# A change to a kernel

A Trainium2 kernel in raw Bass. Each change is traced through the code before it is run; then its result is given, and at the end why.

## The inputs

From the reference program:

~~~python
kernel_name = 'mk_conv_seq_d2_conv_nhwc128_r4_410a8e'
~~~

The reference program's inputs, by name, type and shape:

~~~text
x: float32 [1, 128, 128, 32]
L0_conv_ln1_w: float32 [32]
L0_conv_ln1_b: float32 [32]
L0_conv_left1: float32 [32, 32]
L0_conv_left2: float32 [32, 32]
L0_conv_right1: float32 [32, 32]
L0_conv_right2: float32 [32, 32]
L0_conv_ln2_w: float32 [32]
L0_conv_ln2_b: float32 [32]
L0_conv_out_w: float32 [32, 32]
L0_conv_gate: float32 [32, 32]
L1_conv_W_left: float32 [32, 32]
L1_conv_b_left: float32 [32]
L1_conv_W_right: float32 [32, 32]
L1_conv_b_right: float32 [32]
L1_conv_W_gate: float32 [32, 32]
L1_conv_b_gate: float32 [32]
L1_conv_W_eq: float32 [32, 32]
L1_conv_b_eq: float32 [32]
L1_conv_W_out: float32 [32, 32]
L1_conv_b_out: float32 [32]
L1_conv_ln_scale: float32 [32]
L1_conv_ln_bias: float32 [32]
~~~

## The kernel

This version passes the check below.

~~~python
import concourse.bass as bass
from concourse import mybir
from contextlib import ExitStack
P = 128
CH = 32
GRP = P // CH
CHUNKS = 8
SPC = P // CHUNKS
COLS = SPC * CH
BLK = COLS // P
EPS = 1e-5
MATS = ["left1", "right1", "left2", "right2", "gate0", "out0", "wleft", "weq", "wgate", "wright", "wout"]
VECS = ["ln1_w", "ln1_b", "ln2_w", "ln2_b", "b_left", "b_eq", "b_right", "b_gate"]
ROWS = ["ln_scale", "ln_bias", "b_out"]
SUMS1 = [(0, 1), (1, 2), (2, 3), (3, 4), (4, 6), (6, 8)]
ROOTS1 = [(0, 1), (1, 2), (2, 3), (3, 4), (4, 8)]
OWN_CENTRE = 1
ROOTS3 = [(0, 4), (4, 6), (6, 7), (7, 8)]
FINAL_AT = {8: [0, 1], 9: [2, 3]}
POOL_SQ = 5
def pair_layers(nc, x, weights, rows, out):
    fp32, bf16 = mybir.dt.float32, mybir.dt.bfloat16
    ALU, ACT, AX = mybir.AluOpType, mybir.ActivationFunctionType, mybir.AxisListType
    x_tok_dram = x[0].rearrange("s r c -> r s c")
    out_tok_dram = out[0].rearrange("s r c -> r s c")
    n_w = weights.shape[1]
    with ExitStack() as ctx:
        def sb(name, shape, dt=fp32):
            return ctx.enter_context(nc.sbuf_tensor(name, shape, dt))
        def sem(name):
            return ctx.enter_context(nc.semaphore(name))
        w_rep = sb("w_rep", [P, n_w])
        row_rep = sb("row_rep", [P, len(ROWS), CH])
        mask = sb("mask", [P, GRP, CH])
        ident = sb("ident", [P, P])
        center_blk = sb("center_blk", [P, P])
        lr_blk = sb("lr_blk", [P, GRP, 4, CH])
        gate0_blk = sb("gate0_blk", [P, P])
        out0_raw_blk = sb("out0_raw_blk", [P, P])
        out0_scaled = sb("out0_scaled", [P, CH])
        out0_blk = sb("out0_blk", [P, P])
        q_bias = sb("q_bias", [P, 1])
        leq = sb("leq", [P, CH])
        leq_blk = sb("leq_blk", [P, P])
        leq_bias = sb("leq_bias", [P, 1])
        gate1_blk = sb("gate1_blk", [P, P])
        right_blk = sb("right_blk", [P, P])
        right_bias = sb("right_bias", [P, 1])
        wout_mean = sb("wout_mean", [P, 1])
        wout_c = sb("wout_c", [P, CH])
        wout_blk = sb("wout_blk", [P, P])
        bo_mean = sb("bo_mean", [P, 1])
        bo_c = sb("bo_c", [P, 3, CH])
        bo_part = sb("bo_part", [P, 3, CH], bf16)
        bo_rows = sb("bo_rows", [P, SPC, CH], bf16)
        ones_rows = sb("ones_rows", [P, P], bf16)
        x_tok = sb("x_tok", [P, P, CH])
        xc = sb("xc", [P, P, CH])
        sq = sb("sq", [P, P, CH])
        xnT = sb("xnT", [P, CHUNKS, COLS])
        sig_lr = sb("sig_lr", [P, 3, 2 * COLS // 2])
        lr = sb("lr", [P, 2 * CH, P])
        p_sb = sb("p_sb", [P, CH, P])
        p_sq = sb("p_sq", [P, CH, P])
        acc_p = sb("acc_p", [P, 4, P])
        acc_q = sb("acc_q", [P, 2, 4, P])
        gT = sb("gT", [P, CHUNKS, COLS])
        st = sb("st", [P, 3, P])
        mean = sb("mean", [P, 2, P])
        std = sb("std", [P, 3, P])
        rstd = sb("rstd", [P, 3, P])
        eps = sb("eps", [P, 1])
        t_tok = sb("t_tok", [P, 2, SPC, CH])
        tT = sb("tT", [P, 2, COLS])
        u = sb("u", [P, 2, COLS])
        x1T = sb("x1T", [P, 3, COLS])
        x1_sum = sb("x1_sum", [P, CHUNKS, BLK])
        rsum = sb("rsum", [P, CHUNKS, BLK])
        sig1 = sb("sig1", [P, 2, COLS])
        o_a = sb("o_a", [P, 2, COLS])
        oT = sb("oT", [P, 2, COLS])
        y = lr[:, 0:CH, :].rearrange("p f s -> p (f s)").rearrange("p (s c) -> p s c", c=CH)
        yn = lr[:, CH:2 * CH, :].rearrange("p f s -> p (f s)").rearrange("p (s c) -> p s c", c=CH)
        bank = ctx.enter_context(nc.psum_tensor("bank", [P, 8, COLS], fp32))
        def vec(name):
            i = len(MATS) * CH + VECS.index(name)
            return w_rep[:, i:i + 1]
        def mat(name):
            i = MATS.index(name) * CH
            return w_rep[:, i:i + CH]
        x_in = [sem(f"x_in{c}") for c in range(CHUNKS)]
        w_in, r_in, x_out = sem("w_in"), sem("r_in"), sem("x_out")
        zeroed, consts, blks, dvw, wstep = sem("zeroed"), sem("consts"), sem("blks"), sem("dvw"), sem("wstep")
        ctr_ready, oscaled, wprod, out0_ready = sem("ctr_ready"), sem("oscaled"), sem("wprod"), sem("out0_ready")
        mean1, centred1_pool, centred1, squared1 = sem("mean1"), sem("centred1_pool"), sem("centred1"), sem("squared1")
        var1, root1, rstd1, xn_ready, xn_pool = sem("var1"), sem("root1"), sem("rstd1"), sem("xn_ready"), sem("xn_pool")
        lr_blk_ready = sem("lr_blk_ready")
        step, eps_set, warm = sem("step"), sem("eps_set"), sem("warm")
        xnT_ps, xnT_ready = sem("xnT_ps"), sem("xnT_ready")
        lr_ps, lr_sig, lr_ready = sem("lr_ps"), sem("lr_sig"), sem("lr_ready")
        tri_ps, p_ready, psq_ready = sem("tri_ps"), sem("p_ready"), sem("psq_ready")
        accq_pool, var2, root2, rstd2 = sem("accq_pool"), sem("var2"), sem("root2"), sem("rstd2")
        pool_step = sem("pool_step")
        g_ps, g_ready = sem("g_ps"), sem("g_ready")
        t0_ready, t_ready, tT_ps, tT_ready = sem("t0_ready"), sem("t_ready"), sem("tT_ps"), sem("tT_ready")
        q_ps, xT_ps, u_ready, x1_ready = sem("q_ps"), sem("xT_ps"), sem("u_ready"), sem("x1_ready")
        rs_ps, rs_ready, l_ps, g1_ps, sig1_ready = (
            sem("rs_ps"), sem("rs_ready"), sem("l_ps"), sem("g1_ps"), sem("sig1_ready"))
        oa_ready, oT_ready = sem("oa_ready"), sem("oT_ready")
        y_ps, y_ready, ysq_ready, yn_ready = sem("y_ps"), sem("y_ready"), sem("ysq_ready"), sem("yn_ready")
        var3, root3, rstd3 = sem("var3"), sem("root3"), sem("rstd3")
        scaled, final = sem("scaled"), sem("final")
        TT, Q, XT, L, G, RS, Y = 0, 1, 2, 3, 4, 5, 6
        block = ctx.enter_context(nc.Block())
        @block.sync
        def _(sp):
            for c in range(CHUNKS):
                sp.dma_start(x_tok[:, c * SPC:(c + 1) * SPC, :],
                             x_tok_dram[:, c * SPC:(c + 1) * SPC, :]).then_inc(x_in[c], 16)
            for c in range(CHUNKS):
                sp.wait_ge(final, c + 1)
                sp.dma_start(out_tok_dram[:, c * SPC:(c + 1) * SPC, :],
                             sq[:, c * SPC:(c + 1) * SPC, :]).then_inc(x_out, 16)
            sp.wait_ge(x_out, 16 * CHUNKS)
        @block.gpsimd
        def _(pool):
            nc.gpsimd.memset(mask[:], 0.0).then_inc(zeroed, 1)
            nc.gpsimd.memset(ident[:], 0.0).then_inc(zeroed, 1)
            nc.gpsimd.memset(ones_rows[:], 0.0).then_inc(zeroed, 1)
            pool.wait_ge(zeroed, 3)
            nc.gpsimd.affine_select(out=ident[:], in_=ident[:], compare_op=ALU.not_equal, fill=1.0,
                                    base=0, pattern=[[-1, P]], channel_multiplier=1).then_inc(consts, 1)
            for g in range(GRP):
                pool.wait_ge(consts, 1 + g)
                nc.gpsimd.memset(mask[g * CH:(g + 1) * CH, g, :], 1.0).then_inc(consts, 1)
            for i in range(3):
                pool.wait_ge(consts, 5 + i)
                nc.gpsimd.memset(ones_rows[i * CH:i * CH + 1, :], 1.0).then_inc(consts, 1)
            pool.wait_ge(consts, 8)
            nc.gpsimd.memset(bo_rows[3 * CH:P], 0.0).then_inc(consts, 1)
            def center(b):
                lo, hi = SUMS1[b][0] * SPC, SUMS1[b][1] * SPC
                pool.wait_ge(mean1, b + 1 - OWN_CENTRE)
                nc.gpsimd.tensor_tensor(xc[:, lo:hi, :], x_tok[:, lo:hi, :],
                                        mean[:, 0:1, lo:hi].rearrange("p a s -> p s a").to_broadcast([P, hi - lo, CH]),
                                        ALU.subtract).then_inc(centred1_pool, 1)
            def normalise1(c):
                s = slice(c * SPC, (c + 1) * SPC)
                pool.wait_ge(rstd1, next(n for n, (lo, hi) in enumerate(ROOTS1) if lo <= c < hi) + 1)
                nc.gpsimd.tensor_tensor(xc[:, s, :], xc[:, s, :],
                                        rstd[:, 0:1, s].rearrange("p a s -> p s a").to_broadcast([P, SPC, CH]),
                                        ALU.mult).then_inc(xn_pool, 1)
            def block_diagonal(dst, src):
                nc.gpsimd.tensor_tensor(dst.rearrange("p (g c) -> p g c", g=GRP),
                                        src.rearrange("p (a c) -> p a c", a=1).to_broadcast([P, GRP, CH]),
                                        mask[:], ALU.mult).then_inc(blks, 1)
            pool.wait_ge(consts, 9)
            pool.wait_ge(w_in, 16)
            nc.gpsimd.tensor_scalar(out0_scaled[:], mat("out0"), vec("ln2_w"), None, ALU.mult).then_inc(oscaled, 1)
            block_diagonal(out0_raw_blk[:], mat("out0"))
            nc.gpsimd.tensor_tensor(lr_blk[:],
                                    w_rep[:, 0:4 * CH].rearrange("p (a m c) -> p a m c", a=1, m=4)
                                    .to_broadcast([P, GRP, 4, CH]),
                                    mask[:].rearrange("p g (a c) -> p g a c", a=1).to_broadcast([P, GRP, 4, CH]),
                                    ALU.mult).then_inc(lr_blk_ready, 1)
            center(1)
            center(2)
            normalise1(1)
            center(3)
            normalise1(2)
            center(4)
            normalise1(3)
            center(5)
            block_diagonal(gate0_blk[:], mat("gate0"))
            nc.gpsimd.tensor_tensor(leq[:], mat("wleft"), mat("weq"), ALU.add).then_inc(pool_step, 1)
            nc.gpsimd.tensor_tensor(leq_bias[:], vec("b_left"), vec("b_eq"), ALU.add).then_inc(pool_step, 1)
            nc.gpsimd.tensor_scalar(right_bias[:], vec("b_right"), float(P), None, ALU.mult).then_inc(pool_step, 1)
            for c in range(4, CHUNKS):
                normalise1(c)
            pool.wait_ge(pool_step, 3)
            block_diagonal(leq_blk[:], leq[:])
            block_diagonal(gate1_blk[:], mat("wgate"))
            block_diagonal(right_blk[:], mat("wright"))
            pool.wait_ge(dvw, 1)
            block_diagonal(wout_blk[:], wout_c[:])
            for b in range(1, POOL_SQ):
                pool.wait_ge(psq_ready, b + 1)
                if b > 1:
                    pool.wait_ge(pool_step, 3 + b - 1)
                prev = p_sq[:, 0:4, :] if b == 1 else acc_q[:, 0]
                nc.gpsimd.tensor_tensor(acc_q[:, 0], prev, p_sq[:, 4 * b:4 * b + 4, :],
                                        ALU.add).then_inc(pool_step if b < POOL_SQ - 1 else accq_pool, 1)
            def normalise2(c):
                s = slice(c * SPC, (c + 1) * SPC)
                pool.wait_ge(rstd2, 1 if c < 2 else 2)
                if c >= 2:
                    pool.wait_ge(tT_ps, c - 1)
                nc.gpsimd.tensor_tensor(t_tok[:, c % 2], p_sb[:, :, s].rearrange("p e s -> p s e"),
                                        rstd[:, 1:2, s].rearrange("p a s -> p s a").to_broadcast([P, SPC, CH]),
                                        ALU.mult).then_inc(t_ready, 1)
            def times_right(c):
                pool.wait_ge(oa_ready, c + 1)
                pool.wait_ge(rs_ready, c + 1)
                if c >= 2:
                    pool.wait_ge(y_ps, c - 1)
                nc.gpsimd.tensor_tensor(oT[:, c % 2].rearrange("p (b k) -> p b k", b=BLK),
                                        o_a[:, c % 2].rearrange("p (b k) -> p b k", b=BLK),
                                        rsum[:, c:c + 1, :].rearrange("p a b -> p b a").to_broadcast([P, BLK, P]),
                                        ALU.mult).then_inc(oT_ready, 1)
            def bias3(c):
                s = slice(c * SPC, (c + 1) * SPC)
                pool.wait_ge(scaled, c + 1)
                nc.gpsimd.tensor_tensor(sq[:, s, :], yn[:, s, :], row_rep[:, 1:2, :].to_broadcast([P, SPC, CH]),
                                        ALU.add).then_inc(final, 1)
            pool.wait_ge(r_in, 16)
            normalise2(1)
            for i in range(CHUNKS + 2):
                if i >= 2:
                    times_right(i - 2)
                if i + 2 < CHUNKS:
                    normalise2(i + 2)
                for c in FINAL_AT.get(i, []):
                    bias3(c)
            for c in range(4, CHUNKS):
                bias3(c)
        @block.scalar
        def _(act):
            act.dma_start(w_rep[:], weights.rearrange("(a p) n -> a p n", a=1).to_broadcast([GRP, CH, n_w])
                          ).then_inc(w_in, 16)
            act.dma_start(row_rep[:], rows.rearrange("(a v) c -> a v c", a=1).to_broadcast([P, len(ROWS), CH])
                          ).then_inc(r_in, 16)
            def square1(b):
                lo, hi = SUMS1[b][0] * SPC, SUMS1[b][1] * SPC
                if b < OWN_CENTRE:
                    act.wait_ge(centred1, b + 1)
                else:
                    act.wait_ge(centred1_pool, b + 1 - OWN_CENTRE)
                nc.scalar.activation(sq[:, lo:hi, :], xc[:, lo:hi, :], ACT.Square).then_inc(squared1, 1)
            def root(layer, chunks, done):
                lo, hi = chunks[0] * SPC, chunks[1] * SPC
                nc.scalar.activation(std[:, layer, lo:hi], st[:, layer, lo:hi], ACT.Sqrt, scale=1.0 / CH,
                                     bias=eps[:]).then_inc(done, 1)
            def root1_of(b):
                act.wait_ge(var1, 6 if b == len(ROOTS1) - 1 else b + 1)
                root(0, ROOTS1[b], root1)
            def affine1(c):
                act.wait_ge(xnT_ps, c + 1)
                nc.scalar.activation(xnT[:, c], bank[:, c % 2], ACT.Identity, bias=vec("ln1_b"),
                                     scale=vec("ln1_w")).then_inc(xnT_ready, 1)
            def sigmoid_lr(c, h):
                j = 2 * c + h
                act.wait_ge(lr_ps, j + 1)
                if j >= 3:
                    act.wait_ge(lr_ready, j - 2)
                lo = 2 + 2 * (j % 3)
                src = bank[:, lo:lo + 2].rearrange("p b (s f) -> p (b s) f", f=4 * CH)
                nc.scalar.activation(sig_lr[:, j % 3].rearrange("p (s f) -> p s f", f=2 * CH),
                                     src[:, :, 0:2 * CH], ACT.Sigmoid).then_inc(lr_sig, 1)
            act.wait_ge(eps_set, 1)
            nc.scalar.activation(std[:, 0, 0:1], eps[:], ACT.Sqrt).then_inc(warm, 1)
            act.wait_ge(warm, 1)
            square1(0)
            root1_of(0)
            act.wait_ge(w_in, 16)
            affine1(0)
            square1(1)
            root1_of(1)
            square1(2)
            affine1(1)
            root1_of(2)
            square1(3)
            root1_of(3)
            square1(4)
            for c in range(CHUNKS):
                for h in range(2):
                    sigmoid_lr(c, h)
                if c + 2 < CHUNKS:
                    affine1(c + 2)
                if c == 0:
                    square1(5)
                if c == 1:
                    root1_of(4)
            for b in range(8):
                act.wait_ge(tri_ps, b + 1)
                src = bank[:, b].rearrange("p (e s) -> p e s", e=4)
                nc.scalar.activation(p_sb[:, 4 * b:4 * b + 4, :], src, ACT.Copy).then_inc(p_ready, 1)
                nc.scalar.activation(p_sq[:, 4 * b:4 * b + 4, :], src, ACT.Square).then_inc(psq_ready, 1)
            for c in range(CHUNKS):
                if c == 4:
                    act.wait_ge(var2, 1)
                    root(1, (0, CHUNKS), root2)
                act.wait_ge(g_ps, c + 1)
                nc.scalar.activation(gT[:, c], bank[:, c], ACT.Sigmoid).then_inc(g_ready, 1)
            def evacuate_tT(c):
                act.wait_ge(tT_ps, c + 1)
                if c >= 2:
                    act.wait_ge(q_ps, c - 1)
                nc.scalar.activation(tT[:, c % 2], bank[:, TT], ACT.Copy).then_inc(tT_ready, 1)
            def right_and_gate(c):
                act.wait_ge(rs_ps, c + 1)
                nc.scalar.activation(rsum[:, c], bank[:, RS, 0:BLK], ACT.Identity,
                                     bias=right_bias[:]).then_inc(rs_ready, 1)
                act.wait_ge(g1_ps, c + 1)
                if c >= 2:
                    act.wait_ge(oa_ready, c - 1)
                nc.scalar.activation(sig1[:, c % 2], bank[:, G], ACT.Sigmoid, bias=vec("b_gate")
                                     ).then_inc(sig1_ready, 1)
            def evacuate_y(c):
                s = slice(c * SPC, (c + 1) * SPC)
                src = bank[:, Y + c % 2].rearrange("p (s c) -> p s c", c=CH)
                act.wait_ge(y_ps, c + 1)
                nc.scalar.activation(sq[:, s, :], src, ACT.Square).then_inc(ysq_ready, 1)
                nc.scalar.activation(y[:, s, :], src, ACT.Copy).then_inc(y_ready, 1)
            def root3_of(b):
                act.wait_ge(var3, ROOTS3[b][1])
                root(2, ROOTS3[b], root3)
            for i in range(CHUNKS + 3):
                if i < CHUNKS:
                    evacuate_tT(i)
                if 0 <= i - 2 < CHUNKS:
                    right_and_gate(i - 2)
                if i == 7:
                    root3_of(0)
                if i == CHUNKS + 1:
                    root3_of(1)
                if 0 <= i - 3 < CHUNKS:
                    evacuate_y(i - 3)
            root3_of(2)
            root3_of(3)
        @block.vector
        def _(dve):
            steps = [0]
            def link(instruction):
                steps[0] += 1
                instruction.then_inc(step, 1)
                dve.wait_ge(step, steps[0])
            def mean_of(b):
                lo, hi = SUMS1[b][0] * SPC, SUMS1[b][1] * SPC
                for c in range(*SUMS1[b]):
                    dve.wait_ge(x_in[c], 16)
                link(nc.vector.tensor_reduce(mean[:, 1, lo:hi], x_tok[:, lo:hi, :], AX.X, ALU.add))
                if b < OWN_CENTRE:
                    sums = mean[:, 1:2, lo:hi].rearrange("p a s -> p s a").to_broadcast([P, hi - lo, CH])
                    nc.vector.scalar_tensor_tensor(out=xc[:, lo:hi, :], in0=sums, scalar=-1.0 / CH,
                                                   in1=x_tok[:, lo:hi, :], op0=ALU.mult, op1=ALU.add
                                                   ).then_inc(centred1, 1)
                else:
                    nc.vector.tensor_scalar(mean[:, 0, lo:hi], mean[:, 1, lo:hi], 1.0 / CH, None,
                                            ALU.mult).then_inc(mean1, 1)
            def variance1(b):
                lo, hi = SUMS1[b][0] * SPC, SUMS1[b][1] * SPC
                dve.wait_ge(squared1, b + 1)
                nc.vector.tensor_reduce(st[:, 0, lo:hi], sq[:, lo:hi, :], AX.X, ALU.add).then_inc(var1, 1)
            def inverse1(b):
                lo, hi = ROOTS1[b][0] * SPC, ROOTS1[b][1] * SPC
                dve.wait_ge(root1, b + 1)
                nc.vector.reciprocal(rstd[:, 0, lo:hi], std[:, 0, lo:hi]).then_inc(rstd1, 1)
                if b < OWN_CENTRE:
                    dve.wait_ge(rstd1, b + 1)
                    nc.vector.tensor_tensor(xc[:, lo:hi, :], xc[:, lo:hi, :],
                                            rstd[:, 0:1, lo:hi].rearrange("p a s -> p s a").to_broadcast([P, SPC, CH]),
                                            ALU.mult).then_inc(xn_ready, 1)
            def multiply_lr(c, h):
                j = 2 * c + h
                s = slice(c * SPC + h * SPC // 2, c * SPC + (h + 1) * SPC // 2)
                lo = 2 + 2 * (j % 3)
                src = bank[:, lo:lo + 2].rearrange("p b (s f) -> p (b s) f", f=4 * CH)
                dve.wait_ge(lr_sig, j + 1)
                nc.vector.tensor_tensor(lr[:, :, s].rearrange("p f s -> p s f"), src[:, :, 2 * CH:4 * CH],
                                        sig_lr[:, j % 3].rearrange("p (s f) -> p s f", f=2 * CH),
                                        ALU.mult).then_inc(lr_ready, 1)
            nc.vector.memset(eps[:], EPS).then_inc(eps_set, 1)
            dve.wait_ge(consts, 5)
            nc.vector.scalar_tensor_tensor(out=center_blk[:], in0=mask[:].rearrange("p g c -> p (g c)"),
                                           scalar=-1.0 / CH, in1=ident[:], op0=ALU.mult,
                                           op1=ALU.add).then_inc(ctr_ready, 1)
            mean_of(0)
            mean_of(1)
            variance1(0)
            inverse1(0)
            dve.wait_ge(wprod, 1)
            nc.vector.tensor_tensor(out0_blk[:].rearrange("p (g c) -> p g c", g=GRP),
                                    bank[:, 7, 0:CH].rearrange("p (a c) -> p a c", a=1).to_broadcast([P, GRP, CH]),
                                    mask[:], ALU.mult).then_inc(out0_ready, 1)
            nc.vector.tensor_copy(q_bias[:], bank[:, 7, CH:CH + 1]).then_inc(out0_ready, 1)
            mean_of(2)
            variance1(1)
            inverse1(1)
            mean_of(3)
            variance1(2)
            inverse1(2)
            mean_of(4)
            variance1(3)
            inverse1(3)
            mean_of(5)
            for c in range(CHUNKS):
                multiply_lr(c, 0)
                multiply_lr(c, 1)
                if c < 2:
                    variance1(4 + c)
                if c == 1:
                    inverse1(4)
                if c == 2:
                    dve.wait_ge(w_in, 16)
                    link(nc.vector.tensor_reduce(wout_mean[:], mat("wout"), AX.X, ALU.add))
                    link(nc.vector.tensor_scalar(wout_mean[:], wout_mean[:], 1.0 / CH, None, ALU.mult))
                    nc.vector.tensor_scalar(wout_c[:], mat("wout"), wout_mean[:], None, ALU.subtract).then_inc(dvw, 1)
                if c == 6:
                    dve.wait_ge(r_in, 16)
                    link(nc.vector.tensor_reduce(bo_mean[:], row_rep[:, 2, :], AX.X, ALU.add))
                    link(nc.vector.tensor_scalar(bo_mean[:], bo_mean[:], 1.0 / CH, None, ALU.mult))
                    link(nc.vector.tensor_scalar(bo_c[:, 0], row_rep[:, 2, :], bo_mean[:], None, ALU.subtract))
                    for i in range(3):
                        link(nc.vector.tensor_copy(bo_part[:, i], bo_c[:, i]))
                        if i < 2:
                            link(nc.vector.tensor_tensor(bo_c[:, i + 1], bo_c[:, i], bo_part[:, i], ALU.subtract))
                    for i in range(3):
                        g = slice(i * CH, (i + 1) * CH)
                        nc.vector.tensor_copy(bo_rows[g], bo_part[g, i:i + 1, :].to_broadcast([CH, SPC, CH])
                                              ).then_inc(dvw, 1)
            for b in range(1, 8):
                dve.wait_ge(p_ready, b + 1)
                prev = p_sb[:, 0:4, :] if b == 1 else acc_p[:]
                link(nc.vector.tensor_tensor(acc_p[:], prev, p_sb[:, 4 * b:4 * b + 4, :], ALU.add))
                if b > POOL_SQ:
                    dve.wait_ge(psq_ready, b + 1)
                    prev = p_sq[:, 4 * POOL_SQ:4 * POOL_SQ + 4, :] if b == POOL_SQ + 1 else acc_q[:, 1]
                    link(nc.vector.tensor_tensor(acc_q[:, 1], prev, p_sq[:, 4 * b:4 * b + 4, :], ALU.add))
            link(nc.vector.tensor_tensor(acc_p[:, 0:2], acc_p[:, 0:2], acc_p[:, 2:4], ALU.add))
            link(nc.vector.tensor_tensor(acc_p[:, 0], acc_p[:, 0], acc_p[:, 1], ALU.add))
            link(nc.vector.tensor_tensor(acc_p[:, 1], acc_p[:, 0], acc_p[:, 0], ALU.mult))
            dve.wait_ge(accq_pool, 1)
            link(nc.vector.tensor_tensor(acc_q[:, 0], acc_q[:, 0], acc_q[:, 1], ALU.add))
            link(nc.vector.tensor_tensor(acc_q[:, 0, 0:2], acc_q[:, 0, 0:2], acc_q[:, 0, 2:4], ALU.add))
            link(nc.vector.tensor_tensor(acc_q[:, 0, 0], acc_q[:, 0, 0], acc_q[:, 0, 1], ALU.add))
            nc.vector.scalar_tensor_tensor(out=st[:, 1], in0=acc_p[:, 1], scalar=-1.0 / CH, in1=acc_q[:, 0, 0],
                                           op0=ALU.mult, op1=ALU.add).then_inc(var2, 1)
            dve.wait_ge(root2, 1)
            two = 2 * SPC
            nc.vector.reciprocal(rstd[:, 1, 0:two], std[:, 1, 0:two]).then_inc(rstd2, 1)
            dve.wait_ge(rstd2, 1)
            nc.vector.tensor_tensor(t_tok[:, 0], p_sb[:, :, 0:SPC].rearrange("p e s -> p s e"),
                                    rstd[:, 1:2, 0:SPC].rearrange("p a s -> p s a").to_broadcast([P, SPC, CH]),
                                    ALU.mult).then_inc(t0_ready, 1)
            nc.vector.reciprocal(rstd[:, 1, two:P], std[:, 1, two:P]).then_inc(rstd2, 1)
            def residual0(c):
                dve.wait_ge(q_ps, c + 1)
                dve.wait_ge(g_ready, c + 1)
                link(nc.vector.scalar_tensor_tensor(out=u[:, c % 2], in0=bank[:, Q], scalar=q_bias[:], in1=gT[:, c],
                                                    op0=ALU.add, op1=ALU.mult))
                dve.wait_ge(xT_ps, c + 1)
                if c >= 3:
                    dve.wait_ge(y_ps, c - 2)
                for j in range(BLK):
                    b = slice(j * P, (j + 1) * P)
                    nc.vector.scalar_tensor_tensor(out=x1T[:, c % 3, b], in0=bank[:, XT, b], scalar=0.0,
                                                   in1=u[:, c % 2, b], op0=ALU.add, op1=ALU.add,
                                                   accum_out=x1_sum[:, c, j:j + 1]).then_inc(x1_ready, 1)
            def gated1(c):
                dve.wait_ge(l_ps, c + 1)
                dve.wait_ge(sig1_ready, c + 1)
                if c >= 2:
                    dve.wait_ge(oT_ready, c - 1)
                nc.vector.scalar_tensor_tensor(out=o_a[:, c % 2], in0=bank[:, L], scalar=leq_bias[:],
                                               in1=sig1[:, c % 2], op0=ALU.add, op1=ALU.mult).then_inc(oa_ready, 1)
            def variance3(c):
                s = slice(c * SPC, (c + 1) * SPC)
                dve.wait_ge(ysq_ready, c + 1)
                nc.vector.tensor_reduce(st[:, 2, s], sq[:, s, :], AX.X, ALU.add).then_inc(var3, 1)
            def inverse3(b):
                lo, hi = ROOTS3[b][0] * SPC, ROOTS3[b][1] * SPC
                dve.wait_ge(root3, b + 1)
                nc.vector.reciprocal(rstd[:, 2, lo:hi], std[:, 2, lo:hi]).then_inc(rstd3, 1)
            def scale3(c):
                s = slice(c * SPC, (c + 1) * SPC)
                dve.wait_ge(rstd3, next(n for n, (lo, hi) in enumerate(ROOTS3) if lo <= c < hi) + 1)
                dve.wait_ge(y_ready, c + 1)
                link(nc.vector.tensor_tensor(yn[:, s, :], y[:, s, :],
                                             rstd[:, 2:3, s].rearrange("p a s -> p s a").to_broadcast([P, SPC, CH]),
                                             ALU.mult))
                nc.vector.tensor_tensor(yn[:, s, :], yn[:, s, :], row_rep[:, 0:1, :].to_broadcast([P, SPC, CH]),
                                        ALU.mult).then_inc(scaled, 1)
            dve.wait_ge(out0_ready, 2)
            for i in range(CHUNKS + 2):
                if 0 <= i - 1 < CHUNKS:
                    residual0(i - 1)
                if 0 <= i - 2 < CHUNKS:
                    gated1(i - 2)
                if 0 <= i - 4 < CHUNKS:
                    variance3(i - 4)
                if i == 7:
                    inverse3(0)
                for c in FINAL_AT.get(i, []):
                    scale3(c)
            inverse3(1)
            variance3(6)
            scale3(4)
            inverse3(2)
            scale3(5)
            variance3(7)
            scale3(6)
            inverse3(3)
            scale3(7)
        @block.tensor
        def _(pe):
            def transpose_xn(c):
                if c < OWN_CENTRE:
                    pe.wait_ge(xn_ready, c + 1)
                else:
                    pe.wait_ge(xn_pool, c + 1 - OWN_CENTRE)
                if c >= 2:
                    pe.wait_ge(xnT_ready, c - 1)
                for j in range(BLK):
                    s = c * SPC + j * GRP
                    last = nc.tensor.transpose(bank[:, c % 2, j * P:(j + 1) * P],
                                               xc[:, s:s + GRP, :].rearrange("p s c -> p (s c)"), ident[:])
                last.then_inc(xnT_ps, 1)
            def project_lr(c):
                pe.wait_ge(xnT_ready, c + 1)
                for h in range(2):
                    j = 2 * c + h
                    if j >= 3:
                        pe.wait_ge(lr_ready, j - 2)
                    for n in range(2):
                        k = 2 * h + n
                        last = nc.tensor.matmul(bank[:, 2 + 2 * (j % 3) + n], xnT[:, c, k * P:(k + 1) * P],
                                                lr_blk[:].rearrange("p g m c -> p (g m c)"), start=True, stop=True)
                    last.then_inc(lr_ps, 1)
            pe.wait_ge(consts, 5)
            pe.wait_ge(ctr_ready, 1)
            pe.wait_ge(oscaled, 1)
            nc.tensor.matmul(bank[:, 7, 0:CH], center_blk[:], out0_scaled[:], start=True, stop=True)
            pe.wait_ge(blks, 1)
            nc.tensor.matmul(bank[:, 7, CH:CH + 1], out0_raw_blk[:], vec("ln2_b"), start=True, stop=True
                             ).then_inc(wprod, 1)
            transpose_xn(0)
            transpose_xn(1)
            pe.wait_ge(lr_blk_ready, 1)
            for c in range(CHUNKS):
                if c == 1:
                    pe.wait_ge(out0_ready, 2)
                project_lr(c)
                if c + 2 < CHUNKS:
                    transpose_xn(c + 2)
            pe.wait_ge(lr_ready, 2 * CHUNKS)
            pe.wait_ge(xnT_ready, CHUNKS)
            for e in range(CH):
                last = nc.tensor.matmul(bank[:, e // 4, (e % 4) * P:(e % 4 + 1) * P], lr[:, e, :], lr[:, CH + e, :],
                                        start=True, stop=True)
                if e % 4 == 3:
                    last.then_inc(tri_ps, 1)
            pe.wait_ge(blks, 2)
            for c in range(CHUNKS):
                pe.wait_ge(psq_ready, c + 1)
                nc.tensor.matmul(bank[:, c], gate0_blk[:], xnT[:, c], start=True, stop=True).then_inc(g_ps, 1)
            def transpose_t(c):
                if c == 0:
                    pe.wait_ge(t0_ready, 1)
                else:
                    pe.wait_ge(t_ready, c)
                pe.wait_ge(tT_ready, c) if c else pe.wait_ge(g_ready, TT + 1)
                for j in range(BLK):
                    last = nc.tensor.transpose(bank[:, TT, j * P:(j + 1) * P],
                                               t_tok[:, c % 2, j * GRP:(j + 1) * GRP, :].rearrange("p s c -> p (s c)"),
                                               ident[:])
                last.then_inc(tT_ps, 1)
            def project_q(c):
                pe.wait_ge(tT_ready, c + 1)
                if c:
                    pe.wait_ge(x1_ready, BLK * c)
                else:
                    pe.wait_ge(g_ready, XT + 1)
                nc.tensor.matmul(bank[:, Q], out0_blk[:], tT[:, c % 2], start=True, stop=True).then_inc(q_ps, 1)
                for j in range(BLK):
                    s = c * SPC + j * GRP
                    last = nc.tensor.transpose(bank[:, XT, j * P:(j + 1) * P],
                                               x_tok[:, s:s + GRP, :].rearrange("p s c -> p (s c)"), ident[:])
                last.then_inc(xT_ps, 1)
            def project_1(c):
                pe.wait_ge(x1_ready, BLK * (c + 1))
                pe.wait_ge(rs_ready, c) if c else pe.wait_ge(g_ready, RS + 1)
                nc.tensor.matmul(bank[:, RS, 0:BLK], right_blk[:], x1_sum[:, c], start=True, stop=True
                                 ).then_inc(rs_ps, 1)
                if c:
                    pe.wait_ge(sig1_ready, c)
                nc.tensor.matmul(bank[:, G], gate1_blk[:], x1T[:, c % 3], start=True, stop=True).then_inc(g1_ps, 1)
                if c:
                    pe.wait_ge(oa_ready, c)
                nc.tensor.matmul(bank[:, L], leq_blk[:], x1T[:, c % 3], start=True, stop=True).then_inc(l_ps, 1)
            def project_y(c):
                b = Y + c % 2
                if c >= 2:
                    pe.wait_ge(y_ready, c - 1)
                elif c == 0:
                    pe.wait_ge(g_ready, CHUNKS)
                nc.tensor.matmul(bank[:, b], ones_rows[:], bo_rows[:].rearrange("p s c -> p (s c)"),
                                 start=True, stop=False, skip_group_check=True)
                for j in range(BLK):
                    k = slice(j * P, (j + 1) * P)
                    nc.tensor.matmul(bank[:, b, k], x1T[:, c % 3, k], center_blk[:], start=False, stop=False,
                                     skip_group_check=True)
                pe.wait_ge(oT_ready, c + 1)
                for j in range(BLK):
                    k = slice(j * P, (j + 1) * P)
                    last = nc.tensor.matmul(bank[:, b, k], oT[:, c % 2, k], wout_blk[:], start=False,
                                            stop=j == BLK - 1, skip_group_check=True)
                last.then_inc(y_ps, 1)
            pe.wait_ge(blks, 6)
            pe.wait_ge(dvw, 4)
            pe.wait_ge(consts, 9)
            for i in range(CHUNKS + 3):
                if i < CHUNKS:
                    transpose_t(i)
                if 0 <= i - 1 < CHUNKS:
                    project_q(i - 1)
                if 0 <= i - 2 < CHUNKS:
                    project_1(i - 2)
                if 0 <= i - 3 < CHUNKS:
                    project_y(i - 3)
def kernel(**inputs):
    import numpy as _np
    import concourse.bacc as _bacc
    from concourse import mybir as _mybir
    from concourse.bass_utils import run_bass_kernel_spmd as _run
    a = {k: _np.asarray(v) for k, v in inputs.items()}
    mats = [a["L0_conv_" + n] for n in ("left1", "right1", "left2", "right2", "gate", "out_w")]
    mats += [a["L1_conv_W_" + n] for n in ("left", "eq", "gate", "right", "out")]
    vecs = [a["L0_conv_" + n] for n in ("ln1_w", "ln1_b", "ln2_w", "ln2_b")]
    vecs += [a["L1_conv_b_" + n] for n in ("left", "eq", "right", "gate")]
    rows = [a["L1_conv_ln_scale"], a["L1_conv_ln_bias"], a["L1_conv_b_out"]]
    arrays = {
        "in_x": _np.ascontiguousarray(a["x"]),
        "in_weights": _np.concatenate(mats + [v[:, None] for v in vecs], axis=1),
        "in_rows": _np.stack(rows),
    }
    nc = _bacc.Bacc("TRN2", target_bir_lowering=False, num_devices=1)
    args = [nc.dram_tensor(n, v.shape, _mybir.dt.from_np(v.dtype), kind="ExternalInput").ap()
            for n, v in arrays.items()]
    args.append(nc.dram_tensor("out", a["x"].shape, _mybir.dt.float32, kind="ExternalOutput").ap())
    pair_layers(nc, *args)
    r = _run(nc, [arrays], core_ids=[0])
    return r.results[0]["out"]
~~~

## The check

Each version is built for the chip and then run in the instruction-level simulator with its race detector on. The run must end, and the outputs must be finite and agree with the reference within bounds. A version can fail by a data race, a semaphore race, a deadlock, NaN or inf, wrong values, a read of memory that it has not written, or a refusal by the build. The simulator fills memory that was never written with NaN and refuses most reads of bytes that still belong to an earlier tile.

## Change 1, to the kernel above

~~~diff
--- before.py
+++ after.py
@@ -12,11 +12,14 @@
 MATS = ["left1", "right1", "left2", "right2", "gate0", "out0", "wleft", "weq", "wgate", "wright", "wout"]
 VECS = ["ln1_w", "ln1_b", "ln2_w", "ln2_b", "b_left", "b_eq", "b_right", "b_gate"]
 ROWS = ["ln_scale", "ln_bias", "b_out"]
-SUMS1 = [(0, 1), (1, 2), (2, 3), (3, 4), (4, 6), (6, 8)]
-ROOTS1 = [(0, 1), (1, 2), (2, 3), (3, 4), (4, 8)]
-OWN_CENTRE = 1
-ROOTS3 = [(0, 4), (4, 6), (6, 7), (7, 8)]
-FINAL_AT = {8: [0, 1], 9: [2, 3]}
+SUMS1 = [(0, 8), (8, 16), (16, 32), (32, 48), (48, 64), (64, 96), (96, 128)]
+ROOTS1 = [(0, 8), (8, 16), (16, 32), (32, 48), (48, 64), (64, 128)]
+TURNS = [(0, 8), (8, 16)] + [(16 * n, 16 * n + 16) for n in range(1, 8)]
+OWN_CENTRE = 2
+ROOTS3 = [(0, 3), (3, 5), (5, 6), (6, 7), (7, 8)]
+def holding(ranges, s):
+    return next(n for n, (lo, hi) in enumerate(ranges) if lo <= s < hi)
+FINAL_AT = {7: [0], 8: [1, 2], 9: [3, 4]}
 POOL_SQ = 5
 def pair_layers(nc, x, weights, rows, out):
     fp32, bf16 = mybir.dt.float32, mybir.dt.bfloat16
@@ -88,7 +91,7 @@
         def mat(name):
             i = MATS.index(name) * CH
             return w_rep[:, i:i + CH]
-        x_in = [sem(f"x_in{c}") for c in range(CHUNKS)]
+        x_in = [sem(f"x_in{b}") for b in range(len(SUMS1))]
         w_in, r_in, x_out = sem("w_in"), sem("r_in"), sem("x_out")
         zeroed, consts, blks, dvw, wstep = sem("zeroed"), sem("consts"), sem("blks"), sem("dvw"), sem("wstep")
         ctr_ready, oscaled, wprod, out0_ready = sem("ctr_ready"), sem("oscaled"), sem("wprod"), sem("out0_ready")
@@ -114,9 +117,8 @@
         block = ctx.enter_context(nc.Block())
         @block.sync
         def _(sp):
-            for c in range(CHUNKS):
-                sp.dma_start(x_tok[:, c * SPC:(c + 1) * SPC, :],
-                             x_tok_dram[:, c * SPC:(c + 1) * SPC, :]).then_inc(x_in[c], 16)
+            for b, (lo, hi) in enumerate(SUMS1):
+                sp.dma_start(x_tok[:, lo:hi, :], x_tok_dram[:, lo:hi, :]).then_inc(x_in[b], 16)
             for c in range(CHUNKS):
                 sp.wait_ge(final, c + 1)
                 sp.dma_start(out_tok_dram[:, c * SPC:(c + 1) * SPC, :],
@@ -139,16 +141,16 @@
             pool.wait_ge(consts, 8)
             nc.gpsimd.memset(bo_rows[3 * CH:P], 0.0).then_inc(consts, 1)
             def center(b):
-                lo, hi = SUMS1[b][0] * SPC, SUMS1[b][1] * SPC
+                lo, hi = SUMS1[b]
                 pool.wait_ge(mean1, b + 1 - OWN_CENTRE)
                 nc.gpsimd.tensor_tensor(xc[:, lo:hi, :], x_tok[:, lo:hi, :],
                                         mean[:, 0:1, lo:hi].rearrange("p a s -> p s a").to_broadcast([P, hi - lo, CH]),
                                         ALU.subtract).then_inc(centred1_pool, 1)
-            def normalise1(c):
-                s = slice(c * SPC, (c + 1) * SPC)
-                pool.wait_ge(rstd1, next(n for n, (lo, hi) in enumerate(ROOTS1) if lo <= c < hi) + 1)
-                nc.gpsimd.tensor_tensor(xc[:, s, :], xc[:, s, :],
-                                        rstd[:, 0:1, s].rearrange("p a s -> p s a").to_broadcast([P, SPC, CH]),
+            def normalise1(n):
+                lo, hi = TURNS[n]
+                pool.wait_ge(rstd1, holding(ROOTS1, lo) + 1)
+                nc.gpsimd.tensor_tensor(xc[:, lo:hi, :], xc[:, lo:hi, :],
+                                        rstd[:, 0:1, lo:hi].rearrange("p a s -> p s a").to_broadcast([P, hi - lo, CH]),
                                         ALU.mult).then_inc(xn_pool, 1)
             def block_diagonal(dst, src):
                 nc.gpsimd.tensor_tensor(dst.rearrange("p (g c) -> p g c", g=GRP),
@@ -163,20 +165,20 @@
                                     .to_broadcast([P, GRP, 4, CH]),
                                     mask[:].rearrange("p g (a c) -> p g a c", a=1).to_broadcast([P, GRP, 4, CH]),
                                     ALU.mult).then_inc(lr_blk_ready, 1)
-            center(1)
             center(2)
-            normalise1(1)
             center(3)
             normalise1(2)
             center(4)
             normalise1(3)
             center(5)
+            normalise1(4)
+            center(6)
             block_diagonal(gate0_blk[:], mat("gate0"))
             nc.gpsimd.tensor_tensor(leq[:], mat("wleft"), mat("weq"), ALU.add).then_inc(pool_step, 1)
             nc.gpsimd.tensor_tensor(leq_bias[:], vec("b_left"), vec("b_eq"), ALU.add).then_inc(pool_step, 1)
             nc.gpsimd.tensor_scalar(right_bias[:], vec("b_right"), float(P), None, ALU.mult).then_inc(pool_step, 1)
-            for c in range(4, CHUNKS):
-                normalise1(c)
+            for n in range(5, len(TURNS)):
+                normalise1(n)
             pool.wait_ge(pool_step, 3)
             block_diagonal(leq_blk[:], leq[:])
             block_diagonal(gate1_blk[:], mat("wgate"))
@@ -221,7 +223,7 @@
                     normalise2(i + 2)
                 for c in FINAL_AT.get(i, []):
                     bias3(c)
-            for c in range(4, CHUNKS):
+            for c in range(5, CHUNKS):
                 bias3(c)
         @block.scalar
         def _(act):
@@ -230,22 +232,24 @@
             act.dma_start(row_rep[:], rows.rearrange("(a v) c -> a v c", a=1).to_broadcast([P, len(ROWS), CH])
                           ).then_inc(r_in, 16)
             def square1(b):
-                lo, hi = SUMS1[b][0] * SPC, SUMS1[b][1] * SPC
+                lo, hi = SUMS1[b]
                 if b < OWN_CENTRE:
                     act.wait_ge(centred1, b + 1)
                 else:
                     act.wait_ge(centred1_pool, b + 1 - OWN_CENTRE)
                 nc.scalar.activation(sq[:, lo:hi, :], xc[:, lo:hi, :], ACT.Square).then_inc(squared1, 1)
-            def root(layer, chunks, done):
-                lo, hi = chunks[0] * SPC, chunks[1] * SPC
+            def root(layer, lo, hi, done):
                 nc.scalar.activation(std[:, layer, lo:hi], st[:, layer, lo:hi], ACT.Sqrt, scale=1.0 / CH,
                                      bias=eps[:]).then_inc(done, 1)
             def root1_of(b):
-                act.wait_ge(var1, 6 if b == len(ROOTS1) - 1 else b + 1)
-                root(0, ROOTS1[b], root1)
-            def affine1(c):
-                act.wait_ge(xnT_ps, c + 1)
-                nc.scalar.activation(xnT[:, c], bank[:, c % 2], ACT.Identity, bias=vec("ln1_b"),
+                lo, hi = ROOTS1[b]
+                act.wait_ge(var1, holding(SUMS1, hi - 1) + 1)
+                root(0, lo, hi, root1)
+            def affine1(n):
+                lo, hi = TURNS[n]
+                c, cols = lo // SPC, slice(lo % SPC * CH, ((hi - 1) % SPC + 1) * CH)
+                act.wait_ge(xnT_ps, n + 1)
+                nc.scalar.activation(xnT[:, c, cols], bank[:, n % 2, cols], ACT.Identity, bias=vec("ln1_b"),
                                      scale=vec("ln1_w")).then_inc(xnT_ready, 1)
             def sigmoid_lr(c, h):
                 j = 2 * c + h
@@ -261,25 +265,30 @@
             act.wait_ge(warm, 1)
             square1(0)
             root1_of(0)
+            square1(1)
+            root1_of(1)
             act.wait_ge(w_in, 16)
             affine1(0)
-            square1(1)
-            root1_of(1)
+            affine1(1)
             square1(2)
-            affine1(1)
             root1_of(2)
             square1(3)
             root1_of(3)
             square1(4)
+            affine1(2)
+            root1_of(4)
             for c in range(CHUNKS):
-                for h in range(2):
-                    sigmoid_lr(c, h)
-                if c + 2 < CHUNKS:
-                    affine1(c + 2)
+                sigmoid_lr(c, 0)
                 if c == 0:
                     square1(5)
+                elif c > 1 and c + 1 < CHUNKS:
+                    affine1(c + 2)
+                sigmoid_lr(c, 1)
+                if c == 0:
+                    affine1(3)
+                    square1(6)
                 if c == 1:
-                    root1_of(4)
+                    root1_of(5)
             for b in range(8):
                 act.wait_ge(tri_ps, b + 1)
                 src = bank[:, b].rearrange("p (e s) -> p e s", e=4)
@@ -288,7 +297,7 @@
             for c in range(CHUNKS):
                 if c == 4:
                     act.wait_ge(var2, 1)
-                    root(1, (0, CHUNKS), root2)
+                    root(1, 0, P, root2)
                 act.wait_ge(g_ps, c + 1)
                 nc.scalar.activation(gT[:, c], bank[:, c], ACT.Sigmoid).then_inc(g_ready, 1)
             def evacuate_tT(c):
@@ -313,20 +322,18 @@
                 nc.scalar.activation(y[:, s, :], src, ACT.Copy).then_inc(y_ready, 1)
             def root3_of(b):
                 act.wait_ge(var3, ROOTS3[b][1])
-                root(2, ROOTS3[b], root3)
+                root(2, ROOTS3[b][0] * SPC, ROOTS3[b][1] * SPC, root3)
             for i in range(CHUNKS + 3):
                 if i < CHUNKS:
                     evacuate_tT(i)
                 if 0 <= i - 2 < CHUNKS:
                     right_and_gate(i - 2)
-                if i == 7:
-                    root3_of(0)
-                if i == CHUNKS + 1:
-                    root3_of(1)
+                if i in (6, 8, 9):
+                    root3_of({6: 0, 8: 1, 9: 2}[i])
                 if 0 <= i - 3 < CHUNKS:
                     evacuate_y(i - 3)
-            root3_of(2)
             root3_of(3)
+            root3_of(4)
         @block.vector
         def _(dve):
             steps = [0]
@@ -335,9 +342,8 @@
                 instruction.then_inc(step, 1)
                 dve.wait_ge(step, steps[0])
             def mean_of(b):
-                lo, hi = SUMS1[b][0] * SPC, SUMS1[b][1] * SPC
-                for c in range(*SUMS1[b]):
-                    dve.wait_ge(x_in[c], 16)
+                lo, hi = SUMS1[b]
+                dve.wait_ge(x_in[b], 16)
                 link(nc.vector.tensor_reduce(mean[:, 1, lo:hi], x_tok[:, lo:hi, :], AX.X, ALU.add))
                 if b < OWN_CENTRE:
                     sums = mean[:, 1:2, lo:hi].rearrange("p a s -> p s a").to_broadcast([P, hi - lo, CH])
@@ -348,17 +354,17 @@
                     nc.vector.tensor_scalar(mean[:, 0, lo:hi], mean[:, 1, lo:hi], 1.0 / CH, None,
                                             ALU.mult).then_inc(mean1, 1)
             def variance1(b):
-                lo, hi = SUMS1[b][0] * SPC, SUMS1[b][1] * SPC
+                lo, hi = SUMS1[b]
                 dve.wait_ge(squared1, b + 1)
                 nc.vector.tensor_reduce(st[:, 0, lo:hi], sq[:, lo:hi, :], AX.X, ALU.add).then_inc(var1, 1)
             def inverse1(b):
-                lo, hi = ROOTS1[b][0] * SPC, ROOTS1[b][1] * SPC
+                lo, hi = ROOTS1[b]
                 dve.wait_ge(root1, b + 1)
                 nc.vector.reciprocal(rstd[:, 0, lo:hi], std[:, 0, lo:hi]).then_inc(rstd1, 1)
                 if b < OWN_CENTRE:
                     dve.wait_ge(rstd1, b + 1)
                     nc.vector.tensor_tensor(xc[:, lo:hi, :], xc[:, lo:hi, :],
-                                            rstd[:, 0:1, lo:hi].rearrange("p a s -> p s a").to_broadcast([P, SPC, CH]),
+                                            rstd[:, 0:1, lo:hi].rearrange("p a s -> p s a").to_broadcast([P, hi - lo, CH]),
                                             ALU.mult).then_inc(xn_ready, 1)
             def multiply_lr(c, h):
                 j = 2 * c + h
@@ -378,28 +384,32 @@
             mean_of(1)
             variance1(0)
             inverse1(0)
+            variance1(1)
+            mean_of(2)
+            inverse1(1)
+            mean_of(3)
             dve.wait_ge(wprod, 1)
             nc.vector.tensor_tensor(out0_blk[:].rearrange("p (g c) -> p g c", g=GRP),
                                     bank[:, 7, 0:CH].rearrange("p (a c) -> p a c", a=1).to_broadcast([P, GRP, CH]),
                                     mask[:], ALU.mult).then_inc(out0_ready, 1)
             nc.vector.tensor_copy(q_bias[:], bank[:, 7, CH:CH + 1]).then_inc(out0_ready, 1)
-            mean_of(2)
-            variance1(1)
-            inverse1(1)
-            mean_of(3)
             variance1(2)
+            mean_of(4)
             inverse1(2)
-            mean_of(4)
             variance1(3)
             inverse1(3)
+            variance1(4)
+            inverse1(4)
             mean_of(5)
             for c in range(CHUNKS):
                 multiply_lr(c, 0)
+                if c == 0:
+                    mean_of(6)
                 multiply_lr(c, 1)
                 if c < 2:
-                    variance1(4 + c)
+                    variance1(5 + c)
                 if c == 1:
-                    inverse1(4)
+                    inverse1(5)
                 if c == 2:
                     dve.wait_ge(w_in, 16)
                     link(nc.vector.tensor_reduce(wout_mean[:], mat("wout"), AX.X, ALU.add))
@@ -488,44 +498,43 @@
                     gated1(i - 2)
                 if 0 <= i - 4 < CHUNKS:
                     variance3(i - 4)
-                if i == 7:
-                    inverse3(0)
+                if i in (6, 8):
+                    inverse3({6: 0, 8: 1}[i])
                 for c in FINAL_AT.get(i, []):
                     scale3(c)
-            inverse3(1)
+            inverse3(2)
             variance3(6)
-            scale3(4)
-            inverse3(2)
             scale3(5)
+            inverse3(3)
+            scale3(6)
             variance3(7)
-            scale3(6)
-            inverse3(3)
+            inverse3(4)
             scale3(7)
         @block.tensor
         def _(pe):
-            def transpose_xn(c):
-                if c < OWN_CENTRE:
-                    pe.wait_ge(xn_ready, c + 1)
+            def transpose_xn(n):
+                lo, hi = TURNS[n]
+                if n < OWN_CENTRE:
+                    pe.wait_ge(xn_ready, n + 1)
                 else:
-                    pe.wait_ge(xn_pool, c + 1 - OWN_CENTRE)
-                if c >= 2:
-                    pe.wait_ge(xnT_ready, c - 1)
-                for j in range(BLK):
-                    s = c * SPC + j * GRP
-                    last = nc.tensor.transpose(bank[:, c % 2, j * P:(j + 1) * P],
+                    pe.wait_ge(xn_pool, n + 1 - OWN_CENTRE)
+                if n >= 2:
+                    pe.wait_ge(xnT_ready, n - 1)
+                for s in range(lo, hi, GRP):
+                    k = s % SPC * CH
+                    last = nc.tensor.transpose(bank[:, n % 2, k:k + P],
                                                xc[:, s:s + GRP, :].rearrange("p s c -> p (s c)"), ident[:])
                 last.then_inc(xnT_ps, 1)
-            def project_lr(c):
-                pe.wait_ge(xnT_ready, c + 1)
-                for h in range(2):
-                    j = 2 * c + h
-                    if j >= 3:
-                        pe.wait_ge(lr_ready, j - 2)
-                    for n in range(2):
-                        k = 2 * h + n
-                        last = nc.tensor.matmul(bank[:, 2 + 2 * (j % 3) + n], xnT[:, c, k * P:(k + 1) * P],
-                                                lr_blk[:].rearrange("p g m c -> p (g m c)"), start=True, stop=True)
-                    last.then_inc(lr_ps, 1)
+            def project_lr(c, h):
+                j = 2 * c + h
+                pe.wait_ge(xnT_ready, holding(TURNS, 8 * j) + 1)
+                if j >= 3:
+                    pe.wait_ge(lr_ready, j - 2)
+                for n in range(2):
+                    k = 2 * h + n
+                    last = nc.tensor.matmul(bank[:, 2 + 2 * (j % 3) + n], xnT[:, c, k * P:(k + 1) * P],
+                                            lr_blk[:].rearrange("p g m c -> p (g m c)"), start=True, stop=True)
+                last.then_inc(lr_ps, 1)
             pe.wait_ge(consts, 5)
             pe.wait_ge(ctr_ready, 1)
             pe.wait_ge(oscaled, 1)
@@ -539,11 +548,14 @@
             for c in range(CHUNKS):
                 if c == 1:
                     pe.wait_ge(out0_ready, 2)
-                project_lr(c)
-                if c + 2 < CHUNKS:
+                project_lr(c, 0)
+                if 1 < c < CHUNKS - 1:
+                    transpose_xn(c + 2)
+                project_lr(c, 1)
+                if c < 2:
                     transpose_xn(c + 2)
             pe.wait_ge(lr_ready, 2 * CHUNKS)
-            pe.wait_ge(xnT_ready, CHUNKS)
+            pe.wait_ge(xnT_ready, len(TURNS))
             for e in range(CH):
                 last = nc.tensor.matmul(bank[:, e // 4, (e % 4) * P:(e % 4 + 1) * P], lr[:, e, :], lr[:, CH + e, :],
                                         start=True, stop=True)
~~~

### Trace

1. The hunks, in order.
   - Constants: `SUMS1` and `ROOTS1` now count rows (7 and 6 entries). `TURNS` is new with 9 entries. `OWN_CENTRE` is 2, `ROOTS3` has 5 chunk entries, `holding` and `FINAL_AT` change.
   - Semaphores and sync: `x_in` has 7 semaphores, and the loads of `x_tok` go by `SUMS1` ranges.
   - Pool: `center`, `normalise1(n)` over `TURNS`, their order, and the last `bias3` range (5 to 7).
   - Scalar: `square1`, `root`, `root1_of`, `affine1(n)` with `cols`, their order, and the `root3_of` points 6, 8, 9.
   - Vector: `mean_of`, `variance1`, `inverse1`, their order, and the `inverse3`/`scale3` points.
   - Tensor: `transpose_xn(n)` on banks 0/1, `project_lr(c, h)`, and `pe.wait_ge(xnT_ready, len(TURNS))`.

2. Do the row ranges cover 0..127 consistently? `TURNS[0]`=(0,8), [1]=(8,16), [2]=(16,32), [4]=(48,64), [5]=(64,80), [8]=(112,128). `SUMS1` and `ROOTS1` tile 0..128, and no root range cuts a sum range: (64,128) joins sums 5 and 6. `mean_of(b)` waits `x_in[b]` for exactly the rows its load brought. A centring on Pool reads `x_tok` only after `mean1`, which follows that wait. Covered.

3. Column arithmetic of `affine1` and `transpose_xn`. Turn 0: s=0,4 give k=0,128, bank 0; `cols`=0:256, c=0. Turn 1: s=8,12 give k=256,384, bank 1; `cols`=256:512, c=0. Turn 2: k=0..384, bank 0, c=1, `cols`=0:512. Turn 8: bank 0, c=7. Each write stays in one 512-column bank and each activation reads just what its turn wrote.

4. Reuse of banks 0 and 1. Can a transpose land while ScalarE reads the bank? Turn n waits `xnT_ready` ≥ n-1, the evacuation of turn n-2: turn 2 waits 1, turn 3 waits 2, turn 8 waits 7. The activations run in order 0,1,2 (before the loop), 3 (c=0), then 4..8 (c=2..6). The triangle matmuls wait for 9, which is the full count. No overlap.

5. `project_lr`: j=0 waits holding(0)+1=1; j=1 waits holding(8)+1=2; j=2 and 3 wait 3; j=4 waits 4; j=15 (s=120) waits 9. Half h reads k=0,1 or 2,3, i.e. columns 0:256 or 256:512, matching the two half turns of chunk 0. PE issues turns 0,1, then 2 after j=1, 3 after j=3, 4 after j=4, up to 8 at c=6. Chunk c needs turn c+1, always issued earlier. Banks 6,7 are first reused by j=2, behind `pe.wait_ge(out0_ready, 2)`. Closed.

6. Counts of the first norm. Squares go 0..4, then 5 and 6 at c=0: `squared1` reaches 7. Variances go 0..4, then 5 (c=0) and 6 (c=1). `root1_of(b)` waits holding(SUMS1, hi-1)+1: 1,2,3,4,5,7. Roots and reciprocals both go 0..5. `square1(0)`, `square1(1)` wait `centred1` 1,2; `square1(2)`..(6) wait `centred1_pool` 1..5, with Pool centring 2..6 in order on `mean1` 1..5. `normalise1(2)` waits `rstd1` ≥ 3, (3) 4, (4) 5, (5)..(8) 6. Each is the increment for its own rows.

7. Is the in-place normalisation of `xc` ordered against its readers? For rows 0..15 VectorE multiplies after `root1` b+1, which follows `var1`, which follows `squared1`; the square has therefore read `xc`. Its own reciprocal is waited for by `dve.wait_ge(rstd1, b + 1)`, which matters because the Trainium skill (VectorE page) says the DRAIN does not make a same-engine read-after-write safe. For Pool rows `rstd1` carries the same chain, including the completion of Pool's own centring. PE waits `xn_ready` 1,2 for turns 0,1, and `xn_pool` 1..7 for turns 2..8. The warming write to `std[:, 0, 0:1]` is waited for by `warm`. Ordered.

8. Start-up deadlock? VectorE: mean 0,1, variance 0, inverse 0, variance 1, mean 2, inverse 1, mean 3, wait `wprod`. `wprod` needs only Pool constants, `ctr_ready` and weights, all before `center(2)`. ScalarE: square 0, root 0, square 1, root 1 meet these. `affine1(0)`, (1) need turns 0,1, both from `xn_ready`. Then variance 2 needs square 2, which needs `center(2)` with mean 2 done. `inverse1(2)` follows root 2, and that frees `normalise1(2)` and then `center(4)`, whose mean 4 came earlier. Square 4 is thus reached.

9. ScalarE's `affine1(2)` stands before `root1_of(4)`, on which `inverse1(4)` and `mean_of(5)` depend. Is that a cycle? `affine1(2)` needs turn 2: `xn_pool` 1 (given by step 8), `xnT_ready` 1, and PE past j=0,1, which need `xnT_ready` 2 and `lr_blk_ready`. None depends on root 4. It proceeds.

10. Loop, c=0. `sigmoid_lr(0,0)` uses `lr_ps` 1. `square1(5)` needs `center(5)`: `mean_of(5)` precedes the VectorE loop, and `normalise1(3)` has `rstd1` 4. `multiply_lr(0,0)` then `mean_of(6)`. `sigmoid_lr(0,1)`, then `affine1(3)` needs PE past j=3, i.e. `lr_ready` ≥ 1, given. `square1(6)` needs `center(6)` behind `normalise1(4)` (`rstd1` 5, given) and mean 6, given. `variance1(5)` has square 5.
    c=1: sigmoids j=2,3; `variance1(6)`; `root1_of(5)` waits 7; `inverse1(5)`. No cycle.
    c=2: PE j=4 needs `xnT_ready` 4 and `lr_ready` 2; then turn 4, activated between the sigmoids. c=6: turn 8 likewise. c=7 has none.
    Pool reaches `dvw` only after turn 8's normalisation, so its wait holds nothing PE needs here.

11. Final norm, first root. ScalarE i=6 `root3_of(0)` waits `var3` 3: VectorE's `variance3(2)` at i=6 needs `ysq_ready` 3 (ScalarE i=5). Its `residual0(5)` needs `y_ps` 3, and `gated1(4)` needs `sig1_ready` 5, issued by ScalarE before the root. VectorE's `inverse3(0)` comes after `variance3(2)`. Closed.

12. i=8: `root3_of(1)` waits 5. `variance3(4)` needs `evacuate_y(4)` from ScalarE i=7; `gated1(6)` needs `right_and_gate(6)`, before the root; `residual0(7)` needs `y_ps` 5. i=9: `root3_of(2)` waits 6, and `variance3(5)` needs `evacuate_y(5)` from i=8. The tail goes root 3 on 7, root 4 on 8; VectorE gives variance 6 before `inverse3(3)` and variance 7 before `inverse3(4)`.

13. Does Pool block a product by waiting for `scaled`? At i=7 `bias3(0)` waits 1, met by `scale3(0)` at VectorE i=7, which needs at most `oT_ready` 4 while Pool has given 6. At i=8 it waits 3 with 7 given; VectorE there needs 5. At i=9 it waits 5 after `times_right(7)`. VectorE's `gated1(7)` needs only `oT_ready` 6. No cycle. Output order is 0..7 through `range(5, CHUNKS)`.

14. `scale3(c)` range lookups: chunks 0-2 wait `rstd3` 1, 3-4 wait 2, 5 waits 3, 6 waits 4, 7 waits 5; all are issued earlier on VectorE. `bias3` writes `sq` after `variance3` has read it, by the root chain. `root(1, 0, P, root2)` covers 128 rows, as `(0, CHUNKS)` did.

15. Legality: the broadcasts take `hi - lo` rows, matching their partners. Pool operands stay in SBUF. All PSUM writes are fp32. No buffer grows and there is one semaphore fewer.

16. Every count matches its producer and no wait cycle appears. The riskiest new access is turn 2's transpose over bank 0 after the split chunk 0, closed by `pe.wait_ge(xnT_ready, n - 1)`; the riskiest order is `affine1(2)` ahead of `root1_of(4)`, closed in step 9. The forecast is a pass.

Verdict before the run: it passes the check (chance of passing: 94 in 100).

### Result

The version passed the check.

## Why change 1 passed

A near version failed with a data race:

~~~text
PsumBankConflict: PSUM bank conflict (core 0): Activation READ(bank) and the earlier PE WRITE(bank) both use PSUM bank 0, partitions 0-31, and nothing orders them: the earlier instruction is PE instruction #6 and engine Activation is only synchronized with PE instructions through #4.
Prior Instruction I-808 :  PE Matmult out=[dt.float32@bank_set+384:[[4096, 128], [1, 128]]] in=[dt.float32@ident_set:[[128, 128], [1, 128]], dt.float32@xc_set+384:[[4096, 128], [1, 128]]] start_tensor_calc=True stop_tensor_calc=True is_transpose=True tile_size=(128, 128) tile_position=(0, 0)  update:S[xnT_ps]++1
[cut]
~~~

From that version to this one (the hunks that bear on the fault; 5 others are left out):

~~~diff
--- before.py
+++ after.py
@@ -250,5 +250,5 @@
                 c, cols = lo // SPC, slice(lo % SPC * CH, ((hi - 1) % SPC + 1) * CH)
                 act.wait_ge(xnT_ps, n + 1)
-                nc.scalar.activation(xnT[:, c, cols], bank[:, c % 2, cols], ACT.Identity, bias=vec("ln1_b"),
+                nc.scalar.activation(xnT[:, c, cols], bank[:, n % 2, cols], ACT.Identity, bias=vec("ln1_b"),
                                      scale=vec("ln1_w")).then_inc(xnT_ready, 1)
             def sigmoid_lr(c, h):
@@ -514,14 +515,13 @@
             def transpose_xn(n):
                 lo, hi = TURNS[n]
-                c = lo // SPC
                 if n < OWN_CENTRE:
                     pe.wait_ge(xn_ready, n + 1)
                 else:
                     pe.wait_ge(xn_pool, n + 1 - OWN_CENTRE)
-                if n >= 3:
+                if n >= 2:
                     pe.wait_ge(xnT_ready, n - 1)
                 for s in range(lo, hi, GRP):
                     k = s % SPC * CH
-                    last = nc.tensor.transpose(bank[:, c % 2, k:k + P],
+                    last = nc.tensor.transpose(bank[:, n % 2, k:k + P],
                                                xc[:, s:s + GRP, :].rearrange("p s c -> p (s c)"), ident[:])
                 last.then_inc(xnT_ps, 1)
~~~

The fragile place is chunk 0, now split into two turns, (0, 8) and (8, 16). PE issues `transpose_xn(0)` and `transpose_xn(1)` back to back. Turn 1 has no wait on `xnT_ready`, ScalarE's evacuation count, because `if n >= 2:` excludes it. `affine1(0)` waits only for `xnT_ps` 1, so it may read while turn 1 is written. `bank[:, n % 2, ...]` on both sides keeps this right: turn 0 uses bank 0 and turn 1 uses bank 1. From turn 2 on, `pe.wait_ge(xnT_ready, n - 1)` orders reuse.

The near version used `bank[:, c % 2, ...]`. Both turns have c = 0, so both fell in bank 0. PE issues two weight products, then two transposes for each of the turns 0 and 1: #3 and #4 are turn 0, #5 and #6 are turn 1. The message fits: Activation is synchronized through #4, and the write is #6, at `bank_set+384` from `xc_set+384`, which is row 12. The reader is `affine1(0)`, the only ScalarE read of `bank` that waits for no more than #4.

Their columns are disjoint (0:256 against 256:512), which does not help. The PSUM page of the Trainium skill puts the collision at bank × 32-partition quadrant, and the message names bank 0, partitions 0-31.

The trace in hindsight. The forecast was right. Step 3 decided it, placing turn 0 in bank 0 and turn 1 in bank 1; step 4 added the reuse order from turn 2 (waits 1, 2, up to 7 for turn 8). Step 16 ranks turn 2's reuse of bank 0 as the riskiest access, while the near run broke at turn 1 against the evacuation of turn 0, which step 3's banks cover. The pass settles the doubts of steps 8 to 13 about cycles among `affine1(2)`, `root1_of(4)`, `root3_of` and `bias3` in the simulator. Whether the new order holds on a chip is not run.

To carry over. When a unit of work that owned one PSUM bank is split into turns that separate engines write and read, recompute the bank index per turn; disjoint columns in one bank do not let PE write while ScalarE reads.
